# A change to a kernel

A Trainium2 kernel in raw Bass. Each change is traced through the code before it is run; then its result is given, and at the end why.

## The inputs

From the reference program:

~~~python
kernel_name = 'mk_prb_d1_jaxref_r4_f2e13b'
~~~

The reference program's inputs, by name, type and shape:

~~~text
L0_attn_x: float32 [16, 512, 256]
L0_attn_w_qkv: float32 [768, 256]
L0_attn_w_out: float32 [256, 256]
L0_ffn_wqkv: float32 [2, 256, 1536]
L0_ffn_q_scale: float32 [2, 64]
L0_ffn_k_scale: float32 [2, 64]
L0_ffn_wo: float32 [2, 512, 256]
L0_ffn_ln_g: float32 [2, 256]
L0_ffn_ln_b: float32 [2, 256]
L0_ffn_w1: float32 [2, 256, 1364]
L0_ffn_b1: float32 [2, 1364]
L0_ffn_w2: float32 [2, 682, 256]
L0_ffn_b2: float32 [2, 256]
~~~

## The kernel

This version passes the check below. Parts that the changes do not touch are left out, as marked.

~~~python
from contextlib import ExitStack
import numpy as np
import concourse.bass as bass
from concourse import mybir
ALU = mybir.AluOpType
ACT = mybir.ActivationFunctionType
AX = mybir.AxisListType
F32, F16, BF16, I32 = mybir.dt.float32, mybir.dt.float16, mybir.dt.bfloat16, mybir.dt.int32
P = 128
WSCALE = 1024.0
KBOOST = 32.0
EPS = 1e-5
NORM_MIN = 1e-12
MASKED = -1e30
MAGIC = float(0x5F3759DF)
class Signal:
    def __init__(self, sem, name, per):
        self.sem, self.name, self.per, self.seen = sem, name, per, {}
    def up(self, I, n=1):
        self.seen[I.id] = self.seen.get(I.id, 0) + n
        return self.sem, n
    def at(self, I, n):
        return self.sem, I.b * self.per + (n + 1)
    def now(self, I):
        return self.at(I, self.seen[I.id])
    def before(self, I, k):
        return self.sem, (I.b - (k - 1)) * self.per + 1
class Inst:
    def __init__(self, id, par, add, first=False):
        self.id, self.par, self.add, self.first, self.b = id, par, add, first, None
# ... lines 31 to 33 left out
class PsumPlan:
    def __init__(self, pools, sections, tiles_of, outer, slow):
# ... lines 36 to 38 left out
        for sec in sections:
            turn = {p: {s: n - len(slots_) for n, s in enumerate(slots_)} for p, slots_ in pools.items()}
            now = 0
# ... lines 42 to 68 left out
    for engine in ENGINES:
# ... lines 70 to 109 left out
class Walk:
    def __init__(self, phase, eng, name, batches_per_outer=0):
        self.ph, self.eng, self.name, self.bpo = phase, eng, name, batches_per_outer
    def run(self, steps, layer=None):
        for sec in self.ph.sections:
            if sec.loop:
                with self.eng.Fori(sec.loop[0], sec.loop[1]) as i:
                    self.body(sec, steps, i, layer)
            else:
                self.body(sec, steps, None, layer)
    def body(self, sec, steps, i, layer):
        self.sec, self.i, self.layer = sec, i, layer
# ... lines 122 to 159 left out
def rsqrt(dve, link, v, y, t):
    link(dve.tensor_scalar(t.bitcast(I32), v.bitcast(I32), 1, None, ALU.logical_shift_right))
    link(dve.tensor_scalar(y.bitcast(I32), t.bitcast(I32), -1.0, MAGIC, ALU.mult, ALU.add))
    for _ in range(3):
        link(dve.tensor_tensor(t, y, y, ALU.mult))
        link(dve.scalar_tensor_tensor(t, t, -0.5, v, ALU.mult, ALU.mult))
        link(dve.scalar_tensor_tensor(y, t, 1.5, y, ALU.add, ALU.mult))
# ... lines 167 to 190 left out
def identities(pool, done, mats):
    for m in mats:
        pool.memset(m[:], 0.0).then_inc(done, 1)
    pool.wait_ge(done, len(mats))
# ... lines 195 to 197 left out
def full_attention_phase(nc, counts, x, w_qkv, w_out, out, attn_res):
    B, T, D = x.shape
    NT, NC = T // P, D // P
    H = 16
    DH = D // H
# ... lines 203 to 209 left out
    S = P // 2
# ... lines 211 to 239 left out
    def a(name, par, add, first=False):
        return Inst(name, par, add, first)
    sections = [
# ... lines 243 to 245 left out
        Section("pairs", joined(woven(order, B=a("B_even", 0, lambda i: i * 2), T=a("T_odd", 1, lambda i: i * 2 - 1),
                                      A=a("A_odd", 1, lambda i: i * 2 + 1)),
                                woven(order, B=a("B_odd", 1, lambda i: i * 2 + 1), T=a("T_even", 0, lambda i: i * 2),
                                      A=a("A_even", 0, lambda i: i * 2 + 2))), loop=(1, B // 2 - 1)),
        Section("end", joined(woven(order, B=a("B_14", 0, lambda i: last - 1), T=a("T_13", 1, lambda i: last - 2),
                                    A=a("A_15", 1, lambda i: last)),
# ... lines 252 to 269 left out
    with ExitStack() as ctx:
        def sb(name, shape, dt):
            return ctx.enter_context(nc.sbuf_tensor("m_" + name, shape, dt))
# ... lines 273 to 281 left out
        stats, mv = sb("stats", [P, NT, 6], F32), sb("mv", [P, NT, 2], F32)
        var, rstd, tmp = sb("var", [P, NT], F32), sb("rstd", [P, NT], F32), sb("tmp", [P, NT], F32)
# ... lines 284 to 291 left out
        OT = [sb(f"OT{r}", [P, T], F32) for r in range(2)]
        rden, on = sb("rden", [P, NT * HG], F32), sb("on", [P, NT, D], F32)
        oT_h, oT_l = sb("oT_h", [P, NC, T], F16), sb("oT_l", [P, NC, T], F16)
        mark_r = sb("mark_r", [1, 1], F32)
        mark_v = sb("mark_v", [1, 1], F32)
# ... lines 297 to 302 left out
        mv_ready, rstd_link, rstd_ready = ph.new_signal("mv_ready"), ph.new_signal("rstd_link"), ph.new_signal("rstd_ready")
        xT_h_ready, summed = ph.new_signal("xT_h_ready"), ph.new_signal("summed")
        hi_ready, lo_ready, stacked = ph.new_signal("hi_ready"), ph.new_signal("lo_ready"), ph.new_signal("stacked")
# ... lines 306 to 318 left out
        def _(pe):
# ... lines 320 to 324 left out
            def xt(I):
                pe.wait_ge(*xn_ready.at(I, NT))
                pe.wait_ge(*w.is_free("XT"))
# ... lines 328 to 331 left out
                mm.then_inc(*w.fills("XT"))
            def pq(I, i):
                w.wait(w.is_drained("XT"), w.is_free("PQ", i))
# ... lines 335 to 341 left out
            def pv(I):
                pe.wait_ge(*w.is_free("PV"))
# ... lines 344 to 348 left out
                mm.then_inc(*w.fills("PV"))
# ... lines 350 to 408 left out
        def _(act):
            w = Walk(ph, act, "ACT")
            act.wait_ge(w_loaded, 16)
            act.activation(wq_h[:, :, 0:D], stage_q[:, :, 0:D], ACT.Copy, scale=WSCALE * DH ** -0.5).then_inc(w_hi, 1)
            act.activation(wq_h[:, :, D:3 * D], stage_q[:, :, D:3 * D], ACT.Copy, scale=WSCALE).then_inc(w_hi, 1)
            act.wait_ge(w_loaded, 32)
            act.activation(wo_h[:], stage_o, ACT.Copy, scale=WSCALE).then_inc(w_hi, 1)
            act.wait_ge(const_done, 4)
            act.wait_ge(ones_done, 6)
            def xt(I):
                act.wait_ge(*w.is_full("XT"))
                act.activation(xT_h[:].rearrange("p c t -> p (c t)"), psum[w.slot("XT")][:, :], ACT.Copy)\
                    .then_inc(*xT_h_ready.up(I))
            def pv(I):
                if I.id not in ("A_0", "A_1"):
                    act.wait_ge(*rden_late.before(I, 2))
                act.wait_ge(*w.is_full("PV"))
                act.activation(vm[I.par][:, :, :, 0:DH], psum[w.slot("PV")][:, :].rearrange("p (t h d) -> p t h d", t=NT, h=H),
                               ACT.Copy, scale=1 / WSCALE).then_inc(*w.frees("PV"))
            def sp_(I, i):
                act.wait_ge(*summed.at(I, i + 1))
                act.wait_ge(*stacked.before(I, 1))
                act.activation(hi[i][:], rc[i][:], ACT.Copy).then_inc(*hi_ready.up(I))
# ... lines 432 to 459 left out
        def _(dve):
            w = Walk(ph, dve, "DVE")
            dve.wait_ge(w_hi, 1)
            dve.scalar_tensor_tensor(wq_l[:, :, 0:D], stage_q[:, :, 0:D], WSCALE * DH ** -0.5, wq_h[:, :, 0:D],
                                     ALU.mult, ALU.subtract).then_inc(w_lo, 1)
            dve.wait_ge(w_hi, 2)
            dve.scalar_tensor_tensor(wq_l[:, :, D:3 * D], stage_q[:, :, D:3 * D], WSCALE, wq_h[:, :, D:3 * D],
                                     ALU.mult, ALU.subtract).then_inc(w_lo, 1)
            dve.wait_ge(w_hi, 3)
            dve.scalar_tensor_tensor(wo_l[:], stage_o, WSCALE, wo_h[:], ALU.mult, ALU.subtract).then_inc(w_lo, 1)
            dve.wait_ge(w_lo, 3)
            for m in KT:
                for e in range(2):
                    dve.memset(m[e * S + S // 2:(e + 1) * S, :, :], 1.0).then_inc(const_done, 1)
# ... lines 474 to 476 left out
            def ln(I, part):
                def link(ins):
                    ins.then_inc(*ln_link.up(I))
                    dve.wait_ge(*ln_link.now(I))
                (ln_statistics, None, ln_apply)[part](I, link)
            def ln_statistics(I, link):
                dve.wait_ge(*x_loaded.at(I, 16))
                for t in range(NT):
                    ins = dve.bn_stats(stats[:, t, :], xin[:, t, :])
                link(ins)
                dve.memset(mark_v[:], 0.0)
                for t in range(NT):
                    ins = dve.bn_aggr(mv[:, t, :], stats[:, t, :])
                ins.then_inc(*mv_ready.up(I))
            def ln_apply(I, link):
                dve.wait_ge(*rstd_ready.at(I, 1))
                if not I.first:
                    dve.wait_ge(*xn_stored.before(I, 1))
                for t in range(NT):
                    dve.tensor_scalar(xn[:, t, :], xin[:, t, :], mv[:, t, 0:1], rstd[:, t:t + 1],
                                      ALU.subtract, ALU.mult).then_inc(*xn_ready.up(I))
            def xt(I):
                dve.wait_ge(*xT_h_ready.at(I, 1))
                dve.tensor_tensor(xT_l[:].rearrange("p c t -> p (c t)"), psum[w.slot("XT")][:, :],
                                  xT_h[:].rearrange("p c t -> p (c t)"), ALU.subtract)\
                    .then_inc(*w.frees("XT"))
            def pq(I, i):
                dve.wait_ge(*w.is_full("PQ", i))
                if not I.first:
                    dve.wait_ge(*lo_ready.before(I, 1))
                ps = psum[w.slot("PQ", i)][:, :].rearrange("p (s t) -> p s t", s=2)
                dve.tensor_tensor(rc[i][:], ps, cos_t[:].unsqueeze(1).to_broadcast([P, 2, T]), ALU.mult)
                dve.tensor_tensor(rs[i][:], ps[:, ::-1, :], sin_t[:], ALU.mult).then_inc(*w.frees("PQ", i))
# ... lines 510 to 514 left out
            def mo(I, g):
# ... lines 516 to 518 left out
                dve.reciprocal(rden[:], ps[:, :, DH]).then_inc(*ready.up(I))
                dve.wait_ge(*ready.now(I))
                dve.tensor_tensor(on[:, :, g * HG * DH:(g + 1) * HG * DH].rearrange("p t (j d) -> p t j d", j=HG),
                                  ps[:, :, 0:DH].rearrange("p (t j) d -> p t j d", j=HG),
                                  rden[:].rearrange("p (t j) -> p t j", j=HG).unsqueeze(3).to_broadcast([P, NT, HG, DH]),
                                  ALU.mult).then_inc(*w.frees("MO", g))
# ... lines 525 to 539 left out
        def _(pool):
# ... lines 541 to 547 left out
            def ln(I, part):
                if part != 1:
                    return
                def link(ins):
                    ins.then_inc(*rstd_link.up(I))
                    pool.wait_ge(*rstd_link.now(I))
                pool.wait_ge(*mv_ready.at(I, 1))
                if not I.first:
                    pool.wait_ge(*xn_ready.before(I, 1))
# ... lines 557 to 562 left out
                pool.tensor_tensor(rstd[:], rstd[:], tmp[:], ALU.mult).then_inc(*rstd_ready.up(I))
            def pq(I, i):
                pool.wait_ge(*w.is_drained("PQ", i))
                pool.tensor_tensor(rc[i][:], rc[i][:], rs[i][:], ALU.add).then_inc(*summed.up(I))
            def sp_(I, i):
                pool.wait_ge(*hi_ready.at(I, i + 1))
                pool.tensor_tensor(lo[i][:], rc[i][:], hi[i][:], ALU.subtract).then_inc(*lo_ready.up(I))
            w.run({"LN": ln, "PQ": pq, "SP": sp_})
        @block.sync
        def _(sp):
# ... lines 573 to 581 left out
            def stack(I, k):
# ... lines 583 to 585 left out
                if k == 0 and I.id not in ("A_0", "A_1"):
                    hold(rden_late.before(I, 2))
                hold(lo_ready.at(I, i + 1))
                for part, src in enumerate(order_):
                    r0 = e * S + part * DH + half * HB
                    sp.dma_start(dst[I.par][r0:r0 + HB, :, :], src[i][e * S:(e + 1) * S, half, :]).then_inc(*stacked.up(I, 16))
            def lx(I):
                if not I.first:
                    hold(xn_ready.before(I, 1))
# ... lines 595 to 598 left out
            def ls(I):
                hold(xn_ready.at(I, NT))
                sp.dma_start(out_v[I.b], xn[:]).then_inc(*xn_stored.up(I, 16))
            def mmax(I, g):
                hold(w.is_drained("MM", g))
                for e in range(2):
                    sp.dma_start(QT[I.par][e * S + KR:e * S + KR + 1, g * HG // 2:(g + 1) * HG // 2, :],
# ... lines 606 to 609 left out
            w.run({"LX": lx, "XR": xr_, "LS": ls, "ST": stack, "MM": mmax, "MP": mp})
# ... lines 611 to 615 left out
def layers_phase(nc, counts, wqkv, q_scale, k_scale, wo, ln_g, ln_b, w1, b1, w2, b2, out, attn_res):
    B, T, D = out.shape
    L = wqkv.shape[0]
    NT, NC = T // P, D // P
    W = P
    INNER = wo.shape[1]
    H = 8
    DH = INNER // H
    NP_ = H // 2
    HID = w2.shape[1]
    NF = -(-HID // P)
    TAIL = HID - (NF - 1) * P
    NK = 2 * (NT - 1) * W + W
    G32 = 32
    HALF = P // 2
    base_cos, base_sin = xpos_tables(T, DH, W, 8.0)
    cos_d = nc.inline_tensor(base_cos, name="xpos_cos").ap()
    sin_d = nc.inline_tensor(base_sin, name="xpos_sin").ap()
    last_only = np.zeros((L, 1), np.float32)
    last_only[L - 1] = 1.0
    last_only_d = nc.inline_tensor(last_only, name="last_only").ap()
    order = {
        "PE": """C.V,0 C.V,1 C.V,2 C.V,3 D.OT,0 A.XT D.OT,1 C.ST,0 A.QK,0 C.ST,1 A.QK,1 C.ST,2 A.QK,2 C.ST,3 A.QK,3 D.WO,0 D.WO,1 D.WO,2 D.WO,3 F.W1,0 F.W1,1 C.L1,0 C.L1,1
# ... lines 639 to 649 stand in the diff
    prep = a("prep", lambda i: 0)
    sections = [
        Section("weights", {engine: [("WB", prep)] for engine in ENGINES}),
        Section("first", woven(order, A=a("A_first", lambda i: 0))),
        Section("second", woven(order, A=a("A_second", lambda i: 1), C=a("C_second", lambda i: 0))),
        Section("third", woven(order, A=a("A_third", lambda i: 2), C=a("C_third", lambda i: 1), D=a("D_third", lambda i: 0), N=a("N_third", lambda i: 0))),
        Section("rounds", woven(order, A=a("A", lambda i: i), C=a("C", lambda i: i - 1), D=a("D", lambda i: i - 2),
                                N=a("N", lambda i: i - 2), F=a("F", lambda i: i - 3)), loop=(3, B)),
        Section("last", joined(woven(order, C=a("C_last", lambda i: B - 1), D=a("D_late", lambda i: B - 2), N=a("N_late", lambda i: B - 2), F=a("F_later", lambda i: B - 3)),
                               woven(order, D=a("D_last", lambda i: B - 1), N=a("N_last", lambda i: B - 1), F=a("F_late", lambda i: B - 2)),
                               woven(order, F=a("F_last", lambda i: B - 1)))),
    ]
    pools = {"pair": ["p0", "p1", "p2", "p3"]}
    def tiles_of(step):
        kind, I, *r = step
        return {
            "WB": lambda: [(("WB",), "pair", 1)],
            "XT": lambda: [(("XT",), "pair", 1)],
            "QK": lambda: [(("QK", *r), "pair", 1)],
            "V": lambda: [(("V", *r), "pair", 1)],
            "ST": lambda: [(("STa", *r), "pair", 1), (("STb", *r), "pair", 1)],
            "L1": lambda: [(("L1", 2 * r[0] + e), "pair", 1) for e in range(2)],
            "LM": lambda: [(("LM",), "pair", 1)],
            "L2": lambda: [(("L2", 2 * r[0] + e), "pair", 1) for e in range(2)],
            "PV": lambda: [(("PV", *r), "pair", 1)],
            "OT": lambda: [(("OT", *r), "pair", 1)],
            "WO": lambda: [(("WO",), "pair", 1 if r[0] == 0 else None)],
            "XH": lambda: [(("XH",), "pair", 1)],
            "W1": lambda: [(("W1", *r), "pair", 1)],
            "W2": lambda: [(("W2",), "pair", 1 if r[0] == 0 else None)],
        }.get(kind, lambda: [])()
    with ExitStack() as ctx:
        def sb(name, shape, dt):
            return ctx.enter_context(nc.sbuf_tensor("f_" + name, shape, dt))
        ph = Phase(nc, ctx, "f", counts, pools, sections, tiles_of, outer=L, slow={"QK": 2.5})
        psum = {s: ctx.enter_context(nc.psum_tensor("f_" + s, [P, 1024], F32)) for s in pools["pair"]}
        wq_h, wq_l = sb("wq_h", [P, NC, 3 * INNER], F16), sb("wq_l", [P, NC, 3 * INNER], F16)
# ... lines 687 to 690 left out
        cos_t, sin_t = sb("cos", [P, NT, 2, DH], F32), sb("sin", [P, NT, 2, DH], F32)
        qk_scale, lng, lnb = sb("qk_scale", [P, 2, DH], F32), sb("lng", [P, NC], F32), sb("lnb", [P, NC], F32)
# ... lines 693 to 695 left out
        masks, mask0, sel = sb("masks", [P, 2, P], BF16), sb("mask0", [P, 2, P], BF16), sb("sel", [P, H, P], BF16)
        xs = sb("xs", [P, NT, D], F32)
        xT_h, xT_l = sb("xT_h", [P, NC, T + 2], F16), sb("xT_l", [P, NC, T + 2], F16)
        u = [sb(f"u{t}", [P, 2 * INNER], F32) for t in range(NT)]
        bt, sq = sb("bt", [P, 2 * INNER], F32), sb("sq", [P, 2 * INNER], F32)
        ss, rn, rt = [sb(n, [P, NT, 2 * H], F32) for n in ("ss", "rn", "rt")]
        qst, khh = [[sb(f"{n}{t}", [P, H, 2 * DH], F16) for t in range(NT)] for n in ("qst", "khh")]
        klt = [sb(f"klt{t}", [P, INNER], F16) for t in range(NT)]
        qkt = sb("qkt", [P, 2 * H + NP_, T], F16)
        QT, KH, KL = qkt[:, 0:H], qkt[:, H:2 * H], qkt[:, 2 * H:]
        vl = sb("vl", [P, NT, H, 2 * DH + 1], F16)
        negm, negm4, mT = sb("negm", [P, NT, H], BF16), sb("negm4", [P, NT, P // G32, G32], BF16), sb("mT", [P, T], BF16)
        Pl = [sb(f"Pl{r}", [P, NK], F32) for r in range(2)]
        Pall = sb("Ph", [P, 4, 2, NK], F16)
        Pp = [Pall[:, r] for r in range(4)]
        rden, on = sb("rden", [P, NP_, 2, NT], F32), sb("on", [P, NT, INNER], F32)
        oT_h, oT_l = sb("oT_h", [P, NP_, T], F16), sb("oT_l", [P, NP_, T], F16)
# ... lines 713 to 718 stand in the diff
        hT_h, hT_l = sb("hT_h", [P, NF, T], F16), sb("hT_l", [P, NF, T], F16)
        ar, xr = xh, sb("xr", [P, NT, D], F32)
        mark_v = sb("mark_v", [1, 1], F32)
        mark_x, mark_h = sb("mark_x", [1, 1], F32), sb("mark_h", [1, 1], F32)
        st_q = qkt[:].rearrange("p h t -> p (h t)").bitcast(F32)[:, 0:NC * 3 * INNER].rearrange("p (c n) -> p c n", c=NC)
        st_1 = Pall[:].rearrange("p r e k -> p (r e k)").bitcast(F32)[:, 0:NC * 2 * HID].rearrange("p (c n) -> p c n", c=NC)
        st_2 = hT_h[:].rearrange("p f t -> p (f t)").bitcast(F32).rearrange("p (f n) -> p f n", f=NF)
        st_o = u[0][:].rearrange("p (f n) -> p f n", f=NP_)
        S = ph.new_signal
        wq_loaded, w1_loaded, wo_loaded, tables_loaded = S("wq_loaded"), S("w1_loaded"), S("wo_loaded"), S("tables_loaded")
        w_hi, w_lo, w1_scaled, tables_done = S("w_hi"), S("w_lo"), S("w1_scaled"), S("tables_done")
        x_loaded, xT_h_ready, sq_ready, rn_link = S("x_loaded"), S("xT_h_ready"), S("sq_ready"), S("rn_link")
        bt_used, u_ready, hi_ready, ss_ready, stack_ready = S("bt_used"), S("u_ready"), S("hi_ready"), S("ss_ready"), S("stack_ready")
        rden_ready, oT_h_ready = S("rden_ready"), S("oT_h_ready")
        negm_ready = S("negm_ready")
        rn_ready = S("rn_ready")
        x1_ready, shifted, ar_loaded, xb_ready, z_ready = S("x1_ready"), S("shifted"), S("ar_loaded"), S("xb_ready"), S("z_ready")
        ln_link, xh_ready, xhT_h_ready = S("ln_link"), S("xh_ready"), S("xhT_h_ready")
# ... lines 737 to 743 stand in the diff
        N_CONST, N_MASK = 7, 11
        out_v = out.rearrange("b (t p) d -> b p t d", p=P)
        res_v = attn_res.rearrange("b (t p) d -> b p t d", p=P)
        block = ctx.enter_context(nc.Block())
        def q_hi(r):
            return qst[r][:].rearrange("p h (s d) -> p (h s) d", s=2).rearrange("p (c x) d -> p c x d", x=4)[:, :, 0::3, :]
        def q_lo(r):
            return qst[r][:].rearrange("p h (s d) -> p (h s) d", s=2).rearrange("p (c x) d -> p c x d", x=4)[:, :, 1:3, :]
        def layer_inst(layer):
            I = Inst("layer", 0, None)
# ... lines 754 to 760 left out
        def _(pe):
# ... lines 762 to 764 left out
            def weight_bias(I):
                K = layer_inst(w.layer)
                pe.wait_ge(*w1_loaded.at(K, w1_loaded.per))
                pe.wait_ge(*w.is_free("WB"))
                for g in range(2):
                    for f in range(NF):
                        for c in range(NC):
                            mm = pe.matmul(psum[w.slot("WB")][0:rows(f), g * NF + f:g * NF + f + 1],
                                           st_1[:, c, hidden(g, f)], lnb[:, c:c + 1], start=(c == 0), stop=(c == NC - 1))
                mm.then_inc(*w.fills("WB"))
# ... lines 775 to 784 left out
            def xt(I):
                to_columns("XT", xs, x_loaded.at(I, 16))
            def qk(I, t):
                pe.wait_ge(*xT_ready.at(I, 1))
                pe.wait_ge(*w.is_free("QK", t))
                project("QK", t, (0, INNER))
            def project(key, t, cols):
                for i, n0 in enumerate(cols):
                    for c in range(NC):
                        at = slice(t * P + 1 - c, (t + 1) * P + 1 - c)
                        for k, (a_, b_) in enumerate(((xT_h, wq_h), (xT_h, wq_l), (xT_l, wq_h))):
                            mm = pe.matmul(psum[w.slot(key, t)][:, i * INNER:(i + 1) * INNER], a_[:, c, at],
                                           b_[:, c, n0:n0 + INNER], start=(c == 0 and k == 0), stop=(c == NC - 1 and k == 2))
                mm.then_inc(*w.fills(key, t))
            def v_(I, t):
                pe.wait_ge(*xT_ready.at(I, 1))
                pe.wait_ge(*w.is_free("V", t))
                project("V", t, (2 * INNER,))
            def st(I, t):
                for key, ready, parts in (("STa", q_lo_ready, (qst, khh)), ("STb", stack_ready, (klt,))):
# ... lines 805 to 812 left out
            def l1(I, hp):
                w.wait(w.is_drained("STa", NT - 1), w.is_free("L1", 2 * hp))
                pe.wait_ge(*w.is_free("L1", 2 * hp + 1))
                tiles = [psum[w.slot("L1", 2 * hp + e)] for e in range(2)]
# ... lines 817 to 821 left out
                for n in range(NT):
                    lo = 1 if n == 0 else 0
                    for e, ps in enumerate(tiles):
# ... lines 825 to 827 left out
                        if n == NT - 1:
                            mm.then_inc(*w.fills("L1", 2 * hp + e))
            def lm(I):
                pe.wait_ge(*negm_ready.at(I, 1))
                pe.wait_ge(*w.is_free("LM"))
# ... lines 833 to 835 left out
                mm.then_inc(*w.fills("LM"))
            def l2(I, hp):
                w.wait(w.is_drained("LM"), w.is_free("L2", 2 * hp))
# ... lines 839 to 863 left out
            def pv(I, hp):
                pe.wait_ge(*p_lo_ready.at(I, 2 * hp + 2))
                pe.wait_ge(*w.is_free("PV", hp))
                for e in range(2):
                    h = 2 * hp + e
                    for t in range(NT):
                        for j in range(max(t - 1, 0), t + 1):
                            at = 2 * j + t - j
                            dst = psum[w.slot("PV", hp)][:, e * T + t * (DH + 1):e * T + (t + 1) * (DH + 1)]
                            p_hi, p_lo = [Pp[h % 4][:, part, at * W:(at + 1) * W] for part in range(2)]
# ... lines 874 to 876 left out
                mm.then_inc(*w.fills("PV", hp))
            def ot(I, half):
                pe.wait_ge(*on_ready.at(I, half + 1))
                pe.wait_ge(*w.is_free("OT", half))
# ... lines 881 to 884 left out
                mm.then_inc(*w.fills("OT", half))
# ... lines 886 to 893 left out
            def wo_(I, c):
                pe.wait_ge(*w.is_drained("OT", c // 2))
                if c == 0:
                    pe.wait_ge(*w.is_free("WO"))
                mm = to_rows("WO", range(NT), (c,), NP_, (oT_h, oT_l), wo_h, wo_l)
                if c == NP_ - 1:
                    mm.then_inc(*w.fills("WO"))
            def xh_(I):
                to_columns("XH", xh, xh_ready.at(I, 1))
            def w1_(I, f):
                pe.wait_ge(*xhT_ready.at(I, 1))
                pe.wait_ge(*w.is_free("W1", f))
                if f == NF - 1:
# ... lines 907 to 910 left out
                    mm.then_inc(*w.fills("W1", f))
# ... lines 912 to 917 left out
                mm.then_inc(*w.fills("W1", f))
            def w2_(I, part):
                if part == 0:
                    pe.wait_ge(*w.is_free("W2"))
                pe.wait_ge(*hl_ready.at(I, NF * (part + 1) // 3))
                mm = to_rows("W2", range(NT), range(NF * part // 3, NF * (part + 1) // 3), NF, (hT_h, hT_l), w2_h, w2_l)
                if part == 2:
                    mm.then_inc(*w.fills("W2"))
# ... lines 926 to 929 left out
        def _(act):
            w = Walk(ph, act, "ACT", B)
            act.wait_ge(const_done, N_CONST)
            def weight_hi(I):
                K = layer_inst(w.layer)
                act.wait_ge(*wq_loaded.at(K, wq_loaded.per))
                act.activation(wq_h[:], st_q, ACT.Copy, scale=WSCALE).then_inc(*w_hi.up(K))
                act.wait_ge(*wo_loaded.at(K, wo_loaded.per))
                act.activation(wo_h[:], st_o, ACT.Copy, scale=WSCALE).then_inc(*w_hi.up(K))
                act.activation(w2_h[:, 0:NF - 1, :], st_2[:, 0:NF - 1, :], ACT.Copy, scale=WSCALE)
                act.activation(w2_h[0:TAIL, NF - 1, :], st_2[0:TAIL, NF - 1, :], ACT.Copy, scale=WSCALE).then_inc(*w_hi.up(K))
# ... lines 941 to 946 left out
            def xt(I):
                act.wait_ge(*v_hi_ready.before(I, 1))
                act.wait_ge(*w.is_full("XT"))
                act.activation(xT_h[:, :, 1:T + 1], psum[w.slot("XT")][:, :].rearrange("p (c t) -> p c t", c=NC), ACT.Copy)\
                    .then_inc(*xT_h_ready.up(I))
            def qk(I, t):
                act.wait_ge(*w.is_full("QK", t))
                if t > 0:
                    act.wait_ge(*ss_ready.at(I, t))
                act.activation(sq[:], psum[w.slot("QK", t)][:, :], ACT.Square).then_inc(*sq_ready.up(I))
            def v_(I, t):
                act.wait_ge(*w.is_full("V", t))
                act.activation(vl[:, t, :, 0:DH], psum[w.slot("V", t)][:, 0:INNER].rearrange("p (h d) -> p h d", h=H), ACT.Copy,
                               scale=1 / WSCALE).then_inc(*v_hi_ready.up(I))
            def hi(I, t):
                act.wait_ge(*u_ready.at(I, t + 1))
                src = u[t][:].rearrange("p (i h d) -> p i h d", i=2, h=H)
                act.activation(q_hi(t), src[:, 0].rearrange("p (c e) d -> p c e d", e=2), ACT.Copy)
                act.activation(khh[t][:, :, :].rearrange("p h (s d) -> p h s d", s=2),
                               src[:, 1].unsqueeze(2).to_broadcast([P, H, 2, DH]), ACT.Copy).then_inc(*hi_ready.up(I))
# ... lines 967 to 975 left out
            def lm(I):
                act.wait_ge(*w.is_full("LM"))
                act.activation(mT[:], psum[w.slot("LM")][:, :].bitcast(BF16)[:, 0:T], ACT.Copy).then_inc(*w.frees("LM"))
# ... lines 979 to 985 left out
            def p_hi(I, hp):
                if hp >= 2:
                    act.wait_ge(*w.is_full("PV", hp - 2))
# ... lines 989 to 991 left out
            def ot(I, half):
                act.wait_ge(*w.is_full("OT", half))
                act.activation(oT_h[:, 2 * half:2 * half + 2, :].rearrange("p c t -> p (c t)"), psum[w.slot("OT", half)][:, :], ACT.Copy)\
                    .then_inc(*oT_h_ready.up(I))
            def xh_(I):
                act.wait_ge(*w.is_full("XH"))
                act.activation(xhT_h[:].rearrange("p c t -> p (c t)"), psum[w.slot("XH")][:, :], ACT.Copy).then_inc(*xhT_h_ready.up(I))
            def w1_(I, f):
                n = rows(f)
                act.wait_ge(*w.is_full("W1", f))
                gates = psum[w.slot("W1", f)][0:n, T:2 * T] if f < NF - 1 else psum[w.slot("W1", f)][0:n, 0:T]
                act.activation(G[f % 2][0:n, :], gates, ACT.Gelu, bias=bias[0:n, 1, f:f + 1],
                               scale=1 / WSCALE).then_inc(*g_ready.up(I))
            def h1(I, f):
                n = rows(f)
                act.wait_ge(*w.is_drained("W1", f))
                act.activation(hT_h[0:n, f, :], hp_[f % 3][0:n, :], ACT.Copy, scale=1 / WSCALE).then_inc(*hh_ready.up(I))
                act.wait_ge(*hh_ready.now(I))
                act.activation(hp_[f % 3][0:n, :], hp_[f % 3][0:n, :], ACT.Copy, scale=1 / WSCALE).then_inc(*hs_ready.up(I))
            with act.Fori(0, L) as layer:
                w.run({"WB": weight_hi, "XT": xt, "QK": qk, "V": v_, "HI": hi, "ST": st, "LM": lm, "L2": l2, "PH": p_hi, "OT": ot,
                       "XH": xh_, "W1": w1_, "H1": h1}, layer)
        @block.vector
        def _(dve):
            w = Walk(ph, dve, "DVE", B)
            dve.memset(mT[:], 0.0).then_inc(const_done, 1)
            dve.memset(negm4[:].rearrange("p t g h -> p (t g h)"), 0.0).then_inc(const_done, 1)
            dve.memset(vl[:, :, :, DH:DH + 1].rearrange("p t h o -> p (t h) o"), 1.0).then_inc(const_done, 1)
# ... lines 1020 to 1026 left out
            dve.memset(mark_v[:], 0.0).then_inc(const_done, 1)
            dve.wait_ge(const_done, N_CONST - 2)
            dve.memset(mark_v[:], 0.0).then_inc(const_done, 2)
            def weights(I):
                K = layer_inst(w.layer)
                dve.wait_ge(*w_hi.at(K, 1))
                dve.scalar_tensor_tensor(wq_l[:], st_q, WSCALE, wq_h[:], ALU.mult, ALU.subtract).then_inc(*w_lo.up(K))
                dve.wait_ge(*w_hi.at(K, 2))
                dve.scalar_tensor_tensor(wo_l[:], st_o, WSCALE, wo_h[:], ALU.mult, ALU.subtract).then_inc(*w_lo.up(K))
                dve.wait_ge(*w_hi.at(K, 3))
                dve.scalar_tensor_tensor(w2_l[:, 0:NF - 1, :], st_2[:, 0:NF - 1, :], WSCALE, w2_h[:, 0:NF - 1, :],
                                         ALU.mult, ALU.subtract)
                dve.scalar_tensor_tensor(w2_l[0:TAIL, NF - 1, :], st_2[0:TAIL, NF - 1, :], WSCALE, w2_h[0:TAIL, NF - 1, :],
                                         ALU.mult, ALU.subtract).then_inc(*w_lo.up(K))
                dve.wait_ge(*tables_loaded.at(K, tables_loaded.per))
                for i in range(2):
                    dve.tensor_tensor(cos_t[:, :, i, :], cos_t[:, :, i, :],
                                      qk_scale[:, i:i + 1, :].to_broadcast([P, NT, DH]), ALU.mult).then_inc(*tables_done.up(K))
                    dve.tensor_tensor(sin_t[:, :, i, :].rearrange("p t (s d) -> p t s d", s=2),
                                      sin_t[:, :, i, :].rearrange("p t (s d) -> p t s d", s=2),
                                      qk_scale[:, i, :].rearrange("p (s d) -> p s d", s=2)[:, ::-1, :].unsqueeze(1)
                                      .to_broadcast([P, NT, 2, DH // 2]), ALU.mult).then_inc(*tables_done.up(K))
                dve.wait_ge(*w1_loaded.at(K, w1_loaded.per))
                dve.wait_ge(*w.is_full("WB"))
                wb = psum[w.slot("WB")][:, 0:2 * NF].rearrange("p (g f) -> p g f", g=2)
                dve.tensor_tensor(bias[:, :, 0:NF - 1], wb[:, :, 0:NF - 1], b1_t[:, :, 0:NF - 1], ALU.add)
                dve.tensor_tensor(bias[0:TAIL, :, NF - 1], wb[0:TAIL, :, NF - 1], b1_t[0:TAIL, :, NF - 1], ALU.add)\
                    .then_inc(*w.frees("WB"))
                for c in range(NC):
                    dve.tensor_scalar(st_1[:, c, :], st_1[:, c, :], lng[:, c:c + 1], WSCALE, ALU.mult, ALU.mult)\
                        .then_inc(*w1_scaled.up(K))
                dve.wait_ge(*w1_scaled.at(K, NC))
                dve.tensor_scalar(bias[:, 0, 0:NF - 1], bias[:, 0, 0:NF - 1], WSCALE, None, ALU.mult)
                dve.tensor_scalar(bias[0:TAIL, 0, NF - 1:NF], bias[0:TAIL, 0, NF - 1:NF], WSCALE, None, ALU.mult)
                dve.wait_ge(*w_hi.at(K, 4))
                for g, c0 in ((1, 0), (0, HALF)):
                    dve.tensor_tensor(wt_l[:, :, c0:c0 + TAIL], st_1[:, :, hidden(g, NF - 1)], wt_h[:, :, c0:c0 + TAIL], ALU.subtract)
                dve.tensor_tensor(w1_l[:], st_1, w1_h[:], ALU.subtract).then_inc(*w_lo.up(K))
                dve.wait_ge(*w_lo.at(K, 4))
            def xt(I):
                dve.wait_ge(*xT_h_ready.at(I, 1))
                dve.tensor_tensor(xT_l[:, :, 1:T + 1], psum[w.slot("XT")][:, :].rearrange("p (c t) -> p c t", c=NC),
                                  xT_h[:, :, 1:T + 1], ALU.subtract).then_inc(*w.frees("XT"))
                dve.memset(mark_x[:], 0.0).then_inc(*xT_ready.up(I))
            def qk(I, t):
                ps = psum[w.slot("QK", t)]
                dve.wait_ge(*sq_ready.at(I, t + 1))
                dve.tensor_reduce(ss[:, t, :], sq[:].rearrange("p (h d) -> p h d", d=DH), AX.X, ALU.add).then_inc(*ss_ready.up(I))
                if t == 0:
                    dve.wait_ge(*q_lo_ready.before(I, 1))
                dve.tensor_tensor(u[t][:].rearrange("p (i h d) -> p i h d", i=2, h=H),
                                  ps[:, :].rearrange("p (i h d) -> p i h d", i=2, h=H),
                                  cos_t[:, t, :, :].unsqueeze(2).to_broadcast([P, 2, H, DH]), ALU.mult)
                if t > 0:
                    dve.wait_ge(*bt_used.at(I, t))
                for i in range(2):
                    ins = dve.tensor_tensor(
                        bt[:, i * INNER:(i + 1) * INNER].rearrange("p (h s d) -> p h s d", h=H, s=2),
                        ps[:, i * INNER:(i + 1) * INNER].rearrange("p (h s d) -> p h s d", h=H, s=2)[:, :, ::-1, :],
                        sin_t[:, t, i, :].rearrange("p (s d) -> p s d", s=2).unsqueeze(1).to_broadcast([P, H, 2, DH // 2]),
                        ALU.mult)
                ins.then_inc(*w.frees("QK", t))
            def v_(I, t):
                dve.wait_ge(*v_hi_ready.at(I, t + 1))
                dve.scalar_tensor_tensor(vl[:, t, :, DH + 1:], psum[w.slot("V", t)][:, 0:INNER].rearrange("p (h d) -> p h d", h=H),
                                         1 / WSCALE, vl[:, t, :, 0:DH], ALU.mult, ALU.subtract).then_inc(*w.frees("V", t))
            def p_lo(I, hp):
# ... lines 1094 to 1114 stand in the diff
                    dve.tensor_reduce(negm[:, :, h], psum[w.slot("L1", h)][:, :].rearrange("p (n k) -> p n k", n=NT),
                                      AX.X, ALU.max, negate=True).then_inc(*w.frees("L1", h))
            def lm(I):
                dve.wait_ge(*w.is_drained("L1", H - 1))
                dve.tensor_copy(negm4[:, :, :, 0:H], negm[:].unsqueeze(2).to_broadcast([P, NT, P // G32, H])).then_inc(*negm_ready.up(I))
            def pv(I, hp):
                dve.wait_ge(*w.is_full("PV", hp))
                ps = psum[w.slot("PV", hp)][:, :].rearrange("p (e r) -> p e r", e=2)[:, :, 0:NT * (DH + 1)]\
                    .rearrange("p e (t d) -> p e t d", t=NT)
                dve.reciprocal(rden[:, hp], ps[:, :, :, DH]).then_inc(*rden_ready.up(I))
                dve.wait_ge(*rden_ready.now(I))
                dve.tensor_tensor(on[:, :, hp * P:(hp + 1) * P].rearrange("p t (e d) -> p e t d", e=2), ps[:, :, :, 0:DH],
                                  rden[:, hp].unsqueeze(3).to_broadcast([P, 2, NT, DH]), ALU.mult).then_inc(*w.frees("PV", hp))
                if hp % 2:
                    dve.wait_ge(*w.is_drained("PV", hp))
                    dve.memset(mark_v[:], 0.0).then_inc(*on_ready.up(I))
            def ot(I, half):
                dve.wait_ge(*oT_h_ready.at(I, half + 1))
                dve.tensor_tensor(oT_l[:, 2 * half:2 * half + 2, :].rearrange("p c t -> p (c t)"), psum[w.slot("OT", half)][:, :],
                                  oT_h[:, 2 * half:2 * half + 2, :].rearrange("p c t -> p (c t)"), ALU.subtract)\
                    .then_inc(*w.frees("OT", half))
            def wo_(I, c):
                if c < NP_ - 1:
                    return
                dve.wait_ge(*w.is_full("WO"))
                dve.wait_ge(*xr_loaded.at(I, 16))
                dve.wait_ge(*shifted.before(I, 1))
                dve.wait_ge(*xb_ready.before(I, 1))
                dve.scalar_tensor_tensor(x1[:].rearrange("p t d -> p (t d)"), psum[w.slot("WO")][:, :], 1 / WSCALE,
                                         xr[:].rearrange("p t d -> p (t d)"), ALU.mult, ALU.add).then_inc(*w.frees("WO"))
                dve.memset(mark_v[:], 0.0).then_inc(*x1_ready.up(I))
            def zb(I):
                dve.wait_ge(*xb_ready.at(I, 1))
                dve.wait_ge(*ar_loaded.at(I, 16))
                dve.scalar_tensor_tensor(xb[:].rearrange("p t d -> p (t d)"), ar[:].rearrange("p t d -> p (t d)"), is_last[:, 0:1],
                                         xb[:].rearrange("p t d -> p (t d)"), ALU.mult, ALU.add).then_inc(*z_ready.up(I))
            def ln(I):
                def link(ins):
                    ins.then_inc(*ln_link.up(I))
                    dve.wait_ge(*ln_link.now(I))
                dve.wait_ge(*z_ready.before(I, 1))
                dve.wait_ge(*shifted.at(I, 32))
                for t in range(NT):
                    dve.bn_stats(stats[:, t, 0, :], x1[:, t, 0:D // 2])
                    ins = dve.bn_stats(stats[:, t, 1, :], x1s[:, t, :])
                link(ins)
# ... lines 1161 to 1169 stand in the diff
                                                ALU.subtract, ALU.mult)
                ins.then_inc(*xh_ready.up(I))
            def xh_(I):
                dve.wait_ge(*xhT_h_ready.at(I, 1))
                dve.tensor_tensor(xhT_l[:].rearrange("p c t -> p (c t)"), psum[w.slot("XH")][:, :],
                                  xhT_h[:].rearrange("p c t -> p (c t)"), ALU.subtract).then_inc(*w.frees("XH"))
                dve.memset(mark_h[:], 0.0).then_inc(*xhT_ready.up(I))
            def w1_(I, f):
                n = rows(f)
                if f >= 3:
                    dve.wait_ge(*hl_ready.at(I, f - 2))
                dve.wait_ge(*g_ready.at(I, f + 1))
                r0 = 0 if f < NF - 1 else HALF
                dve.scalar_tensor_tensor(hp_[f % 3][0:n, :], psum[w.slot("W1", f)][r0:r0 + n, 0:T], bias[0:n, 0, f:f + 1],
                                         G[f % 2][0:n, :], ALU.add, ALU.mult).then_inc(*w.frees("W1", f))
            def w2_(I, part):
                if part < 2:
                    return
                dve.wait_ge(*w.is_full("W2"))
                dve.wait_ge(*z_ready.at(I, 1))
# ... lines 1190 to 1204 stand in the diff
            for n, g in enumerate(range(0, P, G32)):
                pool.wait_ge(mask_done, 3 + n)
                pool.affine_select(out=sel[:], in_=sel[:], compare_op=ALU.not_equal, fill=1.0, base=-g,
                                   pattern=[[-1, H], [0, P]], channel_multiplier=1).then_inc(mask_done, 1)
            pool.affine_select(out=masks[:, 0, :], in_=masks[:, 0, :], compare_op=ALU.is_ge, fill=MASKED, base=0,
                               pattern=[[1, P]], channel_multiplier=-1).then_inc(mask_done, 1)
            pool.memset(mask0[:, 0, :], MASKED).then_inc(mask_done, 1)
# ... lines 1212 to 1217 stand in the diff
            def nm(I, t):
                pool.wait_ge(*bt_used.at(I, t + 1))
                pool.wait_ge(*rn_ready.at(I, 1))
                pool.tensor_tensor(u[t][:].rearrange("p (h d) -> p h d", d=DH), u[t][:].rearrange("p (h d) -> p h d", d=DH),
                                   rn[:, t, :].unsqueeze(2).to_broadcast([P, 2 * H, DH]), ALU.mult).then_inc(*u_ready.up(I))
            def sq_(I, t):
                pool.wait_ge(*hi_ready.at(I, t + 1))
                pool.tensor_tensor(q_lo(t), u[t][:, 0:INNER].rearrange("p (c e d) -> p c e d", c=NP_, e=2),
                                   q_hi(t), ALU.subtract).then_inc(*q_lo_ready.up(I))
            def h1(I, f):
                n = rows(f)
                pool.wait_ge(*hs_ready.at(I, f + 1))
                pool.tensor_tensor(hT_l[0:n, f, :], hp_[f % 3][0:n, :], hT_h[0:n, f, :], ALU.subtract).then_inc(*hl_ready.up(I))
            def ls(I):
                pool.wait_ge(*x1_ready.at(I, 1))
# ... lines 1233 to 1239 stand in the diff
            w = Walk(ph, sp, "SP", B)
            ph.start_credits(sp)
            def weights(I):
                K = layer_inst(w.layer)
                layer = w.layer
                done = Inst("layer_before", 0, None)
                done.b = layer * B
                hold(y_stored.at(done, 0))
                sp.wait_ge(const_done, N_CONST)
                def load(done, dst, src):
                    sp.dma_start(dst, src, allow_slow_non_contiguous=True).then_inc(*done.up(K, 16))
# ... lines 1251 to 1268 left out
            def xt(I):
                hold(xT_ready.before(I, 1))
                sp.dma_start(xs[:], out_v[I.local]).then_inc(*x_loaded.up(I, 16))
            def xr_(I):
                hold(x1_ready.before(I, 1))
                sp.dma_start(xr[:], out_v[I.local]).then_inc(*xr_loaded.up(I, 16))
            def lx(I):
                hold(x1_ready.at(I, 1))
                hold(xh_ready.before(I, 1))
                sp.dma_start(x1s[1:P, :, :], x1[0:P - 1, :, D // 2:D]).then_inc(*shifted.up(I, 16))
                sp.dma_start(x1s[0:1, 1:NT, :], x1[P - 1:P, 0:NT - 1, D // 2:D]).then_inc(*shifted.up(I, 16))
            def xh_(I):
                hold(xhT_ready.at(I, 1))
                sp.dma_start(ar[:], res_v[I.local]).then_inc(*ar_loaded.up(I, 16))
            def w2_(I, part):
                if part < 2:
                    return
                hold(w.is_drained("W2"))
                sp.dma_start(out_v[I.local], xb[:]).then_inc(*y_stored.up(I, 16))
            with sp.Fori(0, L) as layer:
                w.run({"WB": weights, "XT": xt, "XR": xr_, "LX": lx, "XH": xh_, "W2": w2_}, layer)
# ... lines 1290 to 1293 left out
def program(nc, counts, x, w_qkv, w_out, wqkv, q_scale, k_scale, wo, ln_g, ln_b, w1, b1, w2, b2, out):
    attn_res = nc.dram_tensor("attn_res", x.shape, F32, kind="Internal").ap()
# ... lines 1296 to 1301 left out
    at = np.arange(n).reshape(3, -1)
# ... lines 1303 to 1319 left out
~~~

## The check

Each version is built for the chip and then run in the instruction-level simulator with its race detector on. The run must end, and the outputs must be finite and agree with the reference within bounds. A version can fail by a data race, a semaphore race, a deadlock, NaN or inf, wrong values, a read of memory that it has not written, or a refusal by the build. The simulator fills memory that was never written with NaN and refuses most reads of bytes that still belong to an earlier tile. The race detector takes semaphore waits and drains, with what follows from them, as order. Queue order serves between TensorE's matmuls and transposes, except in the row-tile case below; on another engine it does not order a compute instruction's write after an earlier compute instruction's read, whatever the distance. It also counts as data races, when nothing orders them, two engines on one PSUM bank and 32-partition quadrant, reads included; two matmuls from different row tiles of one tiling mode into one bank and quadrant; and two Pool instructions in which different Q7 cores both read or both write the same 16 partitions, the cores being counted from each operand's start partition. A wait on an engine's compute instruction covers its earlier compute instructions. Most reads of SBUF or PSUM bytes last written under another tensor's name are refused, padding included.

## Change 1, to the kernel above

~~~diff
--- before.py
+++ after.py
@@ -639,11 +639,10 @@
                F.W1,2 C.L1,2 C.L1,3 F.W1,3 F.W1,4 F.W1,5 C.LM F.W2,0 C.L2,0 F.W2,1 F.W2,2 C.L2,1 C.PV,0 C.L2,2 C.L2,3 C.PV,1 C.PV,2 C.PV,3 N.XH""",
         "ACT": """C.V,0 C.V,1 C.V,2 C.V,3 D.OT,0 A.XT D.OT,1 C.ST,0 A.QK,0 C.ST,1 A.QK,1 C.ST,2 A.QK,2 C.ST,3 A.QK,3 F.W1,0 F.W1,1 F.H1,0 F.W1,2
                F.H1,1 F.W1,3 F.H1,2 F.W1,4 F.H1,3 F.W1,5 C.LM F.H1,4 F.H1,5 A.HI,0 C.L2,0 C.PH,0 C.L2,1 C.PH,1 C.L2,2 C.PH,2 C.L2,3 C.PH,3 A.HI,1 N.XH A.HI,2 A.HI,3""",
-        "DVE": """C.V,0 C.V,1 C.V,2 C.V,3 D.OT,0 A.XT D.OT,1 A.QK,0 A.QK,1 A.QK,2 A.QK,3 D.WO,0 D.WO,1 D.WO,2 D.WO,3 F.W1,0 F.W1,1 C.L1,0 C.L1,1 F.W1,2 C.L1,2 C.L1,3 C.LM A.RN F.W1,3 F.W1,4 F.W1,5
-               F.W2,0 C.PL,0 N.LN F.W2,1 F.W2,2 C.PL,1 A.SH,0 C.PV,0 C.PL,2 C.PL,3 C.PV,1 C.PV,2 C.PV,3 N.XH A.SH,1
-               A.SH,2 N.ZB A.SH,3""",
-        "POOL": """A.QK,0 A.QK,1 A.QK,2 A.QK,3 F.H1,0 F.H1,1 F.H1,2 A.NM,0 F.H1,3 F.H1,4 F.H1,5 A.SQ,0 A.NM,1
-               N.LS A.SQ,1 A.NM,2 A.SQ,2 A.NM,3 A.SQ,3""",
+        "DVE": """C.V,0 C.V,1 C.V,2 C.V,3 D.OT,0 A.XT D.OT,1 A.QK,0 A.QK,1 A.QK,2 A.QK,3 D.WO,0 D.WO,1 D.WO,2 D.WO,3 F.W1,0 F.W1,1 C.L1,0 C.L1,1 F.W1,2 C.L1,2 C.L1,3 C.LM F.W1,3 F.W1,4 F.W1,5
+               F.W2,0 C.PL,0 N.LN F.W2,1 N.LA F.W2,2 C.PL,1 C.PV,0 C.PL,2 C.PL,3 C.PV,1 C.PV,2 C.PV,3 N.XH N.ZB""",
+        "POOL": """A.QK,0 A.QK,1 A.QK,2 A.QK,3 F.H1,0 F.H1,1 F.H1,2 A.RN A.NM,0 F.H1,3 F.H1,4 F.H1,5 A.SQ,0 A.SH,0 A.NM,1
+               N.LR N.LS A.SQ,1 A.SH,1 A.NM,2 A.SQ,2 A.SH,2 A.NM,3 A.SQ,3 A.SH,3""",
         "SP": """F.W2,0 A.XT N.LX F.W2,1 F.W2,2 C.XR N.XH""",
     }
     a = lambda n, add: Inst(n, 0, add)
@@ -713,6 +712,7 @@
         x1, x1s, xb = sb("x1", [P, NT, D], F32), sb("x1s", [P, NT, D // 2], F32), sb("xb", [P, NT, D], F32)
         stats, mv = sb("stats", [P, NT, 2, 6], F32), sb("mv", [P, NT, 2], F32)
         var, rstd, tmp = sb("var", [P, NT], F32), sb("rstd", [P, NT], F32), sb("tmp", [P, NT], F32)
+        factors = sb("factors", [P, 5], F32)
         xh = sb("xh", [P, NT, D], F32)
         xhT_h, xhT_l = sb("xhT_h", [P, NC, T], F16), sb("xhT_l", [P, NC, T], F16)
         G, hp_ = [[sb(f"{n}{r}", [P, T], F32) for r in range(k)] for n, k in (("G", 2), ("hp", 3))]
@@ -737,7 +737,7 @@
         g_ready, hh_ready, hl_ready, y_stored = S("g_ready"), S("hh_ready"), S("hl_ready"), S("y_stored")
         q_lo_ready, hs_ready = S("q_lo_ready"), S("hs_ready")
         p_hi_ready, p_lo_ready, v_hi_ready = S("p_hi_ready"), S("p_lo_ready"), S("v_hi_ready")
-        on_ready = S("on_ready")
+        on_ready, mv_ready, rstd_ready, rstd_link = S("on_ready"), S("mv_ready"), S("rstd_ready"), S("rstd_link")
         xT_ready, xhT_ready, xr_loaded = S("xT_ready"), S("xhT_ready"), S("xr_loaded")
         sp_held = ctx.enter_context(nc.semaphore("f_sp_held"))
         const_done, mask_zero, mask_done = [ctx.enter_context(nc.semaphore("f_" + n)) for n in ("const_done", "mask_zero", "mask_done")]
@@ -1094,21 +1094,6 @@
                 for h in (2 * hp, 2 * hp + 1):
                     dve.wait_ge(*p_hi_ready.at(I, h + 1))
                     dve.tensor_tensor(Pp[h % 4][:, 1, :], Pl[h % 2][:], Pp[h % 4][:, 0, :], ALU.subtract).then_inc(*p_lo_ready.up(I))
-            def rn_(I):
-                def link(ins):
-                    ins.then_inc(*rn_link.up(I))
-                    dve.wait_ge(*rn_link.now(I))
-                def flat(m):
-                    return m[:].rearrange("p t h -> p (t h)")
-                dve.wait_ge(*ss_ready.at(I, NT))
-                dve.wait_ge(*u_ready.before(I, 1))
-                link(dve.tensor_scalar(flat(ss), flat(ss), (NORM_MIN * WSCALE) ** 2, None, ALU.max))
-                rsqrt(dve, link, flat(ss), flat(rn), flat(rt))
-                dve.memset(mark_v[:], 0.0).then_inc(*rn_ready.up(I))
-            def sh(I, t):
-                dve.wait_ge(*hi_ready.at(I, t + 1))
-                dve.tensor_tensor(klt[t][:].rearrange("p (h d) -> p h d", h=H), u[t][:, INNER:].rearrange("p (h d) -> p h d", h=H),
-                                  khh[t][:, :, 0:DH], ALU.subtract).then_inc(*stack_ready.up(I))
             def l1(I, hp):
                 for h in (2 * hp, 2 * hp + 1):
                     dve.wait_ge(*w.is_full("L1", h))
@@ -1161,9 +1146,9 @@
                 dve.memset(mark_v[:], 0.0)
                 for t in range(NT):
                     ins = dve.bn_aggr(mv[:, t, :], stats[:, t].rearrange("p a s -> p (a s)"))
-                link(ins)
-                link(dve.tensor_scalar(var[:], mv[:, :, 1], EPS, None, ALU.add))
-                rsqrt(dve, link, var[:], rstd[:], tmp[:])
+                ins.then_inc(*mv_ready.up(I))
+            def la(I):
+                dve.wait_ge(*rstd_ready.at(I, 1))
                 for t in range(NT):
                     for i, src in enumerate((x1[:, t, 0:D // 2], x1s[:, t, :])):
                         ins = dve.tensor_scalar(xh[:, t, i * (D // 2):(i + 1) * (D // 2)], src, mv[:, t, 0:1], rstd[:, t:t + 1],
@@ -1190,15 +1175,17 @@
                 dve.scalar_tensor_tensor(xb[:].rearrange("p t d -> p (t d)"), psum[w.slot("W2")][:, :], 1 / WSCALE,
                                          xb[:].rearrange("p t d -> p (t d)"), ALU.mult, ALU.add).then_inc(*w.frees("W2"))
             with dve.Fori(0, L) as layer:
-                w.run({"WB": weights, "XT": xt, "QK": qk, "V": v_, "PL": p_lo, "RN": rn_, "SH": sh, "L1": l1, "LM": lm, "PV": pv, "OT": ot, "WO": wo_,
-                       "LN": ln, "ZB": zb, "XH": xh_, "W1": w1_, "W2": w2_}, layer)
+                w.run({"WB": weights, "XT": xt, "QK": qk, "V": v_, "PL": p_lo, "L1": l1, "LM": lm, "PV": pv, "OT": ot, "WO": wo_,
+                       "LN": ln, "LA": la, "ZB": zb, "XH": xh_, "W1": w1_, "W2": w2_}, layer)
         @block.gpsimd
         def _(pool):
             w = Walk(ph, pool, "POOL", B)
             mats = (ident, identb, identf, sel, masks, mask0)
             for m in mats:
                 pool.memset(m[:], 0.0).then_inc(mask_zero, 1)
-            pool.wait_ge(mask_zero, len(mats))
+            for n, v in enumerate((EPS, -0.5, 0.5, 1.5, (NORM_MIN * WSCALE) ** 2)):
+                pool.memset(factors[:, n:n + 1], v).then_inc(mask_zero, 1)
+            pool.wait_ge(mask_zero, len(mats) + 5)
             for m in (ident, identb, identf):
                 pool.affine_select(out=m[:], in_=m[:], compare_op=ALU.not_equal, fill=1.0, base=0,
                                    pattern=[[-1, P]], channel_multiplier=1).then_inc(mask_done, 1)
@@ -1212,6 +1199,35 @@
             for m in (masks, mask0):
                 pool.affine_select(out=m[:, 1, :], in_=m[:, 1, :], compare_op=ALU.is_ge, fill=MASKED, base=0,
                                    pattern=[[-1, P]], channel_multiplier=1).then_inc(mask_done, 1)
+            def roots(link, v, y, t):
+                def factor(n):
+                    return factors[:, n:n + 1].to_broadcast([P, v.shape[1]])
+                link(pool.tensor_tensor(y, v, factor(1), ALU.pow))
+                link(pool.tensor_tensor(t, y, y, ALU.mult))
+                link(pool.tensor_tensor(t, t, v, ALU.mult))
+                link(pool.tensor_tensor(t, t, factor(2), ALU.mult))
+                link(pool.tensor_tensor(t, factor(3), t, ALU.subtract))
+                return pool.tensor_tensor(y, y, t, ALU.mult)
+            def rn_(I):
+                def link(ins):
+                    ins.then_inc(*rn_link.up(I))
+                    pool.wait_ge(*rn_link.now(I))
+                def flat(m):
+                    return m[:].rearrange("p t h -> p (t h)")
+                pool.wait_ge(*ss_ready.at(I, NT))
+                link(pool.tensor_tensor(flat(ss), flat(ss), factors[:, 4:5].to_broadcast([P, NT * 2 * H]), ALU.max))
+                roots(link, flat(ss), flat(rn), flat(rt)).then_inc(*rn_ready.up(I))
+            def lr(I):
+                def link(ins):
+                    ins.then_inc(*rstd_link.up(I))
+                    pool.wait_ge(*rstd_link.now(I))
+                pool.wait_ge(*mv_ready.at(I, 1))
+                link(pool.tensor_tensor(var[:], mv[:, :, 1], factors[:, 0:1].to_broadcast([P, NT]), ALU.add))
+                roots(link, var[:], rstd[:], tmp[:]).then_inc(*rstd_ready.up(I))
+            def sh(I, t):
+                pool.wait_ge(*hi_ready.at(I, t + 1))
+                pool.tensor_tensor(klt[t][:].rearrange("p (h d) -> p h d", h=H), u[t][:, INNER:].rearrange("p (h d) -> p h d", h=H),
+                                   khh[t][:, :, 0:DH], ALU.subtract).then_inc(*stack_ready.up(I))
             def qk(I, t):
                 pool.wait_ge(*w.is_drained("QK", t))
                 pool.tensor_tensor(u[t][:], u[t][:], bt[:], ALU.add).then_inc(*bt_used.up(I))
@@ -1233,7 +1249,7 @@
                 pool.wait_ge(*y_stored.at(I, 0))
                 pool.tensor_tensor(xb[:], x1[:], b2_t[:].unsqueeze(1).to_broadcast([P, NT, D]), ALU.add).then_inc(*xb_ready.up(I))
             with pool.Fori(0, L) as layer:
-                w.run({"QK": qk, "NM": nm, "SQ": sq_, "H1": h1, "LS": ls}, layer)
+                w.run({"QK": qk, "RN": rn_, "SH": sh, "LR": lr, "NM": nm, "SQ": sq_, "H1": h1, "LS": ls}, layer)
         @block.sync
         def _(sp):
             hold = lambda at: stop(sp, at, sp_held)
~~~

### Trace

1. The hunks, in order.
- `order`: DVE loses `A.RN` and `A.SH,*`, gains `N.LA` between `F.W2,1` and `F.W2,2`, and `N.ZB` goes last. POOL gains `A.RN`, `A.SH,t` and `N.LR`.
- New SBUF `factors` [P,5] F32.
- New signals `mv_ready`, `rstd_ready`, `rstd_link`.
- DVE `rn_` and `sh` are removed, with the waits on `ss_ready`, `u_ready.before` and `hi_ready`.
- `ln` ends at `mv_ready`; the new `la` waits for `rstd_ready` and writes `xh`.
- The DVE step table changes.
- Pool memsets five `factors` columns, and its `mask_zero` wait grows by 5.
- New Pool functions `roots`, `rn_`, `lr`, `sh`, touching `ss`, `rn`, `rt`, `var`, `rstd`, `tmp`, `klt`.
- The Pool step table changes.

2. Are `factors` written before use? The five memsets each add 1 to `mask_zero`, after six for `mats`, and `pool.wait_ge(mask_zero, len(mats) + 5)` asks for 11, the full total. Only a complete set meets it. The columns are EPS, -0.5, 0.5, 1.5, (NORM_MIN·WSCALE)². `rn_` uses column 4, `lr` column 0, `roots` 1, 2, 3. All indices match. The buffer is 20 bytes per partition, so a space sum is skipped.

3. Is the arithmetic right? `roots` makes y = v^-0.5, t = y·y·v·0.5, then 1.5 - t, then y·(1.5 - t), one Newton step for 1/sqrt(v). The floor is (1.024e-9)² ≈ 1.05e-18, normal in fp32; y is at most about 1e9 and y² about 1e18, both finite. `flat(ss)` is [P, 64] with NT=4 and H=8, and `v.shape[1]` gives 64; for `var` it gives 4. All operands are SBUF, so the GpSimd ban on PSUM is not touched. Whether `ALU.pow` is accepted in a Pool `tensor_tensor` is not shown; the printed Pool tail of the first phase, `rstd, rstd, tmp, ALU.mult`, has the same last line, but its lines 557 to 562 are left out. A small risk remains.

4. Dependent Pool operations. The Trainium skill's GPSIMD page warns that consecutive Pool instructions are no barrier between cores. Every step but the last of `roots` goes through `link`, which waits on its own semaphore. The last one increments `rn_ready`, and `nm` has `pool.wait_ge(*rn_ready.at(I, 1))`. For `lr` the last increments `rstd_ready`, read by DVE after its wait. Every new operand starts at partition 0, so no core crosses another's partitions.

5. Without `u_ready.before`, can the next `rn_` overwrite `rn` while an old `nm` reads it? Queue order would not settle this write after read. For batch b, `NM,3` raises `u_ready` to its fourth count; ACT `hi` t=3 waits `u_ready.at(I, 4)` and raises `hi_ready`; Pool `SQ,3` waits `hi_ready.at(I, 4)`. That wait precedes the `A.RN` of batch b+1. The rewrite is ordered, and `rt` is covered through `rn_ready`.

6. Can DVE write the next batch's `ss` while Pool still reads it? `tensor_reduce(ss[:, t, :])` at t=0 comes before the `q_lo_ready` wait, so that one does not help. It does follow `dve.wait_ge(*sq_ready.at(I, 1))`. ACT issues that Square after its previous `A.HI,3`, which waited for all four `u_ready`, and Pool raised those after `rn_ready`. The chain holds from section "first", where ACT also ends with `HI,3`, through the rounds.

7. `sh` on Pool reads `u[t]`; when does DVE overwrite it? `q_lo_ready.before(I, 1)` counts four `SQ` of the previous batch. Pool's order ends `A.SQ,3 A.SH,3`, so `SH,0` to `SH,2` lie before `SQ,3` but `SH,3` does not. Can the DVE write to `u[3]` meet `SH,3`? Before `QK,3`, DVE at t=1 and t=2 executed `dve.wait_ge(*bt_used.at(I, t))`, raised by this batch's Pool `QK,0` and `QK,1`, which come after the old `SH,3` on Pool. A wait on a compute instruction covers the earlier compute instructions of its engine, so `u[3]` is safe. `bt` at t=0 is covered by the `q_lo_ready` wait, since the old Pool `QK,3` precedes `SQ,3`.

8. `khh` and `klt`. Pool `sh` waits `hi_ready.at(I, t + 1)`, which covers ACT's `khh` write and, through ACT's `u_ready` wait, Pool's `u` product. ACT's next `khh[t]` write waits for next-batch `u_ready`, a later Pool instruction than every old `SH`. PE reads `klt` in `C.ST`, ahead of `A.QK,3` on PE. ACT waits for `is_full("QK", 3)` before `A.HI,0`, so the new `SH,0` lies after those reads. `stack_ready` gets four increments per batch from one engine, as before.

9. `u[0]` is also `st_o`. The next layer's load is held by `hold(y_stored.at(done, 0))`, for all of the layer's stores. The last of these depends on `F_last` Pool `H1`, issued after the last `A` round. Pool's `SH` reads are finished by then.

10. The split of LN. DVE's last `bn_aggr` raises `mv_ready`; Pool `lr` waits for it; DVE `la` waits for `rstd_ready`. `la` thereby also sees its own `mv`. Next round, `bn_stats` over `stats` is after the `rstd_ready` wait, hence after the old `bn_aggr`. `mv` is rewritten after DVE's `N.XH` wait on `xhT_h_ready`, which descends from `xh_ready`, the last increment of `la`. Pool rewrites `rstd` only after the next `mv_ready`, a DVE instruction following the old `la`; that DVE stream had waited on the old `rstd_ready`, so `tmp` and `var` are ordered too.

11. `xh` is also `ar`. The old `zb` read of `ar` and the new `la` write sit on DVE; `ln` keeps `dve.wait_ge(*z_ready.before(I, 1))` ahead of `la`. The reload of `x1s` is held by `xh_ready.before`, and the next `x1` write follows the `N.XH` wait.

12. Deadlock in a middle round. DVE `W1,3` to `W1,5` need `hl_ready` 1 to 3, from Pool `H1,0` to `H1,2`, which precede `A.RN`. `A.RN` needs `ss_ready` 4, early on DVE. `la` needs Pool `LR`, behind `SQ,0`, `SH,0`, `NM,1`; those need ACT `HI,0`, which follows `F.H1,5` and needs `NM,0`. `LN` needs `C.PL,0`, from ACT `PH,0`, from PE `C.L2,0` after `F.W2,0` with `hl_ready` 2. Nothing there waits on `la`. DVE then drains W2, SP stores, and Pool `LS` on `y_stored` proceeds, after `LR` on its queue. `ZB` needs `LS` and the `ar` load, which needs `xhT_ready` from `N.XH`. ACT `HI,1` before `N.XH` needs only `NM,1`; `HI,2` needs `NM,2`, after `LS`. There is no cycle.

13. The ends. In "first" Pool runs only the `A` steps; in "third" there is no F, so `LS` finds old stores complete. In "last", without A, `LR` needs only `LN`, and `LN` needs `shifted` from `N.LX`, after `x1_ready`. No trip closes a loop. The signal sizing (`per`) and the starting credits are in lines left out.

14. Weighing. The riskiest new access is the read of `u[3]` in `SH,3`, outside the `q_lo_ready` count; it closes on `dve.wait_ge(*bt_used.at(I, t))`. The unshown acceptance of `pow` on Pool is the remaining doubt. The forecast is a pass.

Verdict before the run: it passes the check (chance of passing: 87 in 100).

### Result

The version was refused by the build.

~~~text
AssertionError: tensor_tensor on nc.gpsimd: max with in0 dt.float32, in1 dt.float32 and out dt.float32 has no Pool-engine datapath: with a floating-point out the Pool engine runs only pow, or add, subtract and mult on floating-point inputs (neuron-cc: NCC_IBIR766 "the Pool engine only supports pow/add/subtract/mult for float TensorTensor", or NCC_IXCG966 / NCC_IXCG083 when in0 is a 32- or 64-bit integer); use nc.vector.tensor_tensor
  line 1252, in _: w.run({"QK": qk, "RN": rn_, "SH": sh, "LR": lr, "NM": nm, "SQ": sq_, "H1": h1, "LS": ls}, layer)
  line 119, in run: self.body(sec, steps, None, layer)
  line 131, in body: steps[kind](I, *args)
  line 1218, in rn_: link(pool.tensor_tensor(flat(ss), flat(ss), factors[:, 4:5].to_broadcast([P, NT * 2 * H]), ALU.max))
~~~

## Trying a fix

The message refuses `max` in a Pool `tensor_tensor` with float32 in and out: on that engine a floating-point output allows only pow, add, subtract and mult. Line 1218 is the first link of `rn_`, `ss` against `factors[:, 4:5]` with `ALU.max`. The change set this off by moving the floor from a DVE `tensor_scalar` to Pool. A repair must keep a zero sum of squares away from pow with -0.5, using an allowed operation. Adding column 4, about 1.05e-18, does this: zero still becomes the floor, a sum above about 1.8e-11 rounds to itself in fp32, and only sums near the floor differ, by at most the factor 2. Clamping on DVE would be exact, but would put work back where the change removed it. The other new Pool operations, in `roots`, `lr` and `sh`, use only allowed ones.

~~~diff
--- before.py
+++ after.py
@@ -1216,5 +1216,5 @@
                     return m[:].rearrange("p t h -> p (t h)")
                 pool.wait_ge(*ss_ready.at(I, NT))
-                link(pool.tensor_tensor(flat(ss), flat(ss), factors[:, 4:5].to_broadcast([P, NT * 2 * H]), ALU.max))
+                link(pool.tensor_tensor(flat(ss), flat(ss), factors[:, 4:5].to_broadcast([P, NT * 2 * H]), ALU.add))
                 roots(link, flat(ss), flat(rn), flat(rt)).then_inc(*rn_ready.up(I))
             def lr(I):
~~~

The link now uses an operation that the message names as allowed, with unchanged operands, count and wait, so no order or signal total moves. The sums are nonnegative, so pow gets a positive base, and ordinary norms keep their bits. The message also names pow as allowed, which removes the trace's main doubt. What remains is a race or an order fault that the refusal hid, since the version has never run; a pass is likely. Chance of passing: 86 in 100.

The patched version passed the check.

The pass confirms that `ALU.add` cures the fault and that nothing it hid fails the check; the patched version was not run on a chip. The floor stays on Pool, but the exact `max` is given up. "a sum above about 1.8e-11 rounds to itself" is false: below 2^-35, about 2.9e-11, the addition can still change the result, as at 2e-11, by one rounding step. So "only sums near the floor differ" is too narrow as well: sums millions of times the floor can differ, though only slightly.

## Why change 1 failed

The rule comes from the build's message: what a floating-point `tensor_tensor` may compute depends on the engine, and Pool's short list leaves out the maximum. Before the change, the floor was `dve.tensor_scalar(flat(ss), flat(ss), (NORM_MIN * WSCALE) ** 2, None, ALU.max)`, so the list for Pool never applied to it.

On a chip. The build refuses this version, so no program exists and nothing reaches a chip.

The trace in hindsight. Step 3 went wrong. It checked the arithmetic and the memory of the new Pool operands, and raised doubt about an opcode, but only about `ALU.pow`, which the message allows. It never asked whether `ALU.max` in `rn_` is a Pool operation on F32, though step 2 had matched column 4 to `rn_`. Step 14 carried the same misplaced doubt into the forecast.

The printed code gave a warning sign: every printed elementwise Pool `tensor_tensor` of the old kernel uses `ALU.mult`, `ALU.add` or `ALU.subtract`, while the one floor on `ss` sat on DVE. That should have made `max` the first operation to question. The Trainium skill's GPSIMD page, in its engine-selection table, even names add/mul/max on a tile as VectorE work, though on grounds of speed rather than legality.

Step 6's chain for the reuse of `ss` rests on ACT's `A.HI,3` and reads soundly. The patched version keeps that order and passed with it.

To carry over. When elementwise work moves from DVE to Pool, check each ALU operation with its dtypes against what Pool accepts: by the build's message, a floating-point `tensor_tensor` there takes only pow, add, subtract and mult, so a max floor in that form cannot move to Pool. It can stay on DVE or be rewritten, as here by adding the floor, which is a different function: the result is up to twice the exact one at the floor, and the difference shrinks above it.
